# A change to a kernel

A Trainium2 kernel in Tile for eight cores. Each change is traced through the code before it is run; then its result is given, and at the end why.

## The inputs

From the reference program:

~~~python
kernel_name = 'mk_prb_d1_jaxref_r8_4fb7e9'
~~~

The reference program's inputs, by name, type and shape, before any split over the cores:

~~~text
L0_attn_x: bfloat16 [1, 2048, 128]
L0_attn_w_qkv: bfloat16 [3072, 128]
L0_attn_w_fproj: bfloat16 [64, 32]
L0_attn_b_fproj: bfloat16 [64]
L0_attn_w_out: bfloat16 [128, 1024]
L0_attn_b_out: bfloat16 [128]
L0_ffn_w_router: bfloat16 [8, 128]
L0_ffn_w_gate: bfloat16 [256, 128]
L0_ffn_w_down: bfloat16 [8, 128, 256]
~~~

## The kernel

This version passes the check below.

~~~python
import numpy as np
import ml_dtypes
from concourse import mybir
import concourse.bass as bass
from concourse.libnrt import PhysicalAddress
from concourse.replica_groups import get_dma_mask_from_physical, logical_to_physical_core_id
F = mybir.ActivationFunctionType
A = mybir.AluOpType
AX = mybir.AxisListType
BF = mybir.dt.bfloat16
F32 = mybir.dt.float32
N = 2048
D = 128
NT = 16
HD = 64
NE = 8
CAP = 320
EPS = 1e-5
SAFE = 1e25
def input_shard_spec():
    return {}
def _tables():
    bf = ml_dtypes.bfloat16
    pos = (np.arange(128)[None, :] * NT + np.arange(NT)[:, None]).reshape(-1).astype(np.float32)
    freqs = (10000.0 ** (-np.arange(0, HD, 2, dtype=np.float32) / HD)).astype(np.float32)
    ang = (pos[None, :] * freqs[:, None]).astype(np.float64)
    cos = np.repeat(np.cos(ang), 2, axis=0)
    sin = np.repeat(np.sin(ang), 2, axis=0)
    cs = np.stack([np.tile(cos, (2, 1)), np.tile(sin, (2, 1))], axis=1)
    ff = np.arange(1, 17, dtype=np.float64)
    fa = pos[None, :].astype(np.float64) * ff[:, None]
    four = np.concatenate([np.sin(fa), np.cos(fa), np.ones((1, N))], axis=0)
    ident = np.eye(128)
    tri = np.triu(np.ones((128, 128)), 1)
    return cs.astype(bf), four.astype(bf), np.concatenate([ident, tri], axis=1).astype(bf)
def _peers(arm):
    first = arm.logical - arm.logical % 8
    phys = [logical_to_physical_core_id(first + r, arm.node_id_4) for r in range(8)]
    return arm.logical % 8, arm.pa.phys, phys
def kernel(tc, ins, outs):
    nc = tc.nc
    x = ins["L0_attn_x"]
    wqkv = ins["L0_attn_w_qkv"]
    wf = ins["L0_attn_w_fproj"]
    bfp = ins["L0_attn_b_fproj"]
    wout = ins["L0_attn_w_out"]
    bout = ins["L0_attn_b_out"]
    wr = ins["L0_ffn_w_router"]
    wg = ins["L0_ffn_w_gate"]
    wd = ins["L0_ffn_w_down"]
    out = outs[0]
    cs_np, four_np, cm_np = _tables()
    cs_d = nc.inline_tensor(cs_np, name="rope_cs")
    four_d = nc.inline_tensor(four_np, name="fourier")
    cm_d = nc.inline_tensor(cm_np, name="cmats")
    PE, ACT = mybir.EngineType.PE, mybir.EngineType.Activation
    DVE, POOL = mybir.EngineType.DVE, mybir.EngineType.Pool
    with (
        tc.sbuf_pool(name="const", bufs=1) as cp,
        tc.sbuf_pool(name="work", bufs=2) as wk,
        tc.psum_pool(name="ps", bufs=2) as ps,
    ):
        nc.scalar.preload_act_table_set("natural_log_exp_and_others")
        S = [ps.tile([128, 2, 512], F32, tag=f"s{k}", bufs=1, name=f"s{k}") for k in range(3)]
        O = ps.tile([128, 512], F32, tag="o", bufs=1, name="o")
        X = ps.tile([128, 512], F32, tag="x", bufs=1, name="x")
        bank = [X[:]]
        def slot(dt=F32):
            return bank[0] if dt == F32 else bank[0].bitcast(dt)
        xt = cp.tile([128, 9, D], BF, name="xt")
        xb = cp.tile([128, 2, D], BF, name="xb")
        xv = x[0, :, :].rearrange("(p i) d -> p i d", i=NT)
        cm = cp.tile([128, 256], BF, name="cm")
        ident = cm[:, 0:128]
        tri = cm[:, 128:256]
        wqk = cp.tile([128, 3, D], BF, name="wqk")
        cs = cp.tile([128, 2, N], BF, name="cs")
        four = cp.tile([33, N], BF, name="four")
        wfs = cp.tile([64, 32], BF, name="wfs")
        wft = cp.tile([33, 128], BF, name="wft")
        wos = cp.tile([128, 8, D], BF, name="wos")
        wgs = cp.tile([128, 2, D], BF, name="wgs")
        wrs = cp.tile([8, D], BF, name="wrs")
        wds = cp.tile([128, NE, 256], BF, name="wds")
        bo = cp.tile([128, D], BF, name="bo")
        def ldx(c):
            nc.sync.dma_start(out=xt[:, 4 * c : 4 * c + 4, :], in_=xv[:, 4 * c : 4 * c + 4, :])
        def ldcs(c, q=nc.sync):
            q.dma_start(out=cs[:, :, 512 * c : 512 * c + 512], in_=cs_d[:, :, 512 * c : 512 * c + 512])
        ldx(0)
        apid = nc.scalar.partition_id()
        nc.scalar.dma_start(
            out=wqk[:],
            in_=wqkv[:, :].rearrange("(j o) d -> o j d", j=3)[bass.ds(apid * 128, 128), :, :],
        )
        nc.scalar.dma_start(out=xt[:, 8, :], in_=xv[:, bass.ds(apid + 8, 1), :].rearrange("p i d -> p (i d)"))
        ldx(1)
        nc.sync.dma_start(out=cm[:], in_=cm_d[:, :])
        ldcs(0)
        nc.sync.dma_start(out=wfs[:], in_=wf[:, :])
        nc.sync.dma_start(
            out=wft[32:33, :].rearrange("o (r d) -> o r d", r=2),
            in_=bfp[:].unsqueeze(0).unsqueeze(0).to_broadcast([1, 2, 64]),
        )
        nc.sync.dma_start(out=four[:], in_=four_d[:, :])
        ldcs(1)
        ldcs(2)
        ldcs(3)
        nc.sync.dma_start(out=wrs[:], in_=wr[:, :])
        nc.sync.dma_start(out=wgs[:], in_=wg[:, :].rearrange("(a o) d -> o a d", o=128))
        nc.sync.dma_start(out=wds[:], in_=wd[:, :, :].rearrange("e d h -> d e h"))
        spid = nc.sync.partition_id()
        nc.sync.dma_start(out=xb[:], in_=xv[:, bass.ds(spid * 2, 2), :])
        nc.sync.dma_start(out=bo[:], in_=bout[:].unsqueeze(0).to_broadcast([128, D]))
        nc.sync.dma_start(out=wos[:], in_=wout[:, :].rearrange("o (r d) -> o r d", d=128))
        vpid = nc.vector.partition_id()
        epsb = cp.tile([128, 1], F32, name="epsb")
        vaug = cp.tile([128, NT, 2, 65], BF, name="vaug")
        wT = cp.tile([128, 5, 128], BF, name="wT")
        st = cp.tile([128, 9, 6], F32, name="st")
        mv = cp.tile([128, 9, 2], F32, name="mv")
        rstd = cp.tile([128, 9], F32, name="rstd")
        recall = cp.tile([128, NT, 2], F32, name="recall")
        xn = cp.tile([128, 9, D], BF, name="xn")
        xnT = cp.tile([128, N], BF, name="xnT")
        fenc = cp.tile([128, N], BF, name="fenc")
        qT = cp.tile([128, N], BF, name="qT")
        kT = cp.tile([128, N], BF, name="kT")
        recvA = cp.tile([128, 8, 256], BF, name="recvA")
        recvB = cp.tile([128, 8, 544], BF, name="recvB")
        flags = recvB[:, 0, 512:544].rearrange("p (i h) -> p i h", h=2)
        resall = cp.tile([128, 8, 2, D], BF, name="resall")
        res = cp.tile([128, 2, D], BF, name="res")
        base = cp.tile([128, 2, D], F32, name="base")
        woT = cp.tile([128, 8, D], BF, name="woT")
        lgE = cp.tile([128, NT, NE], F32, name="lgE")
        comb = cp.tile([128, NT, NE], F32, name="comb")
        wrT = cp.tile([128, NE], BF, name="wrT")
        wgT = cp.tile([128, 256], BF, name="wgT")
        wdT = cp.tile([128, 2, NE, D], BF, name="wdT")
        ones = cp.tile([128, 1], BF, name="ones")
        nc.vector.memset(epsb[:], EPS)
        nc.vector.memset(ones[:], 1.0)
        nc.gpsimd.memset(vaug[:, :, :, 64:65], 1.0)
        warm = cp.tile([128, 512], BF, name="warm")
        nc.vector.memset(warm[:], 0.0)
        nc.gpsimd.memset(resall[:].rearrange("p r j d -> p (r j d)").bitcast(F32), 0.0)
        nc.gpsimd.memset(recvA[:].rearrange("p r c -> p (r c)").bitcast(F32), 0.0)
        nc.gpsimd.memset(recvB[:].rearrange("p r c -> p (r c)").bitcast(F32), 0.0)
        nc.gpsimd.memset(recvB[:, :, 512:544], 1.0)
        def stats(c):
            for i in range(4 * c, 4 * c + 4):
                nc.vector.bn_stats(st[:, i, :], xt[:, i, :])
            for i in range(4 * c, 4 * c + 4):
                nc.vector.bn_aggr(mv[:, i, :], st[:, i, :])
        def head_weights(tw):
            nc.scalar.copy(wT[:, 0:3, :], tw[:, 0:384].rearrange("p (j d) -> p j d", j=3))
            src = tw[:, 0:256].rearrange("p (g i two) -> p g i two", g=4, two=2)
            dst = wT[:, 3:5, :].rearrange("p j (h two i) -> p (j h) two i", h=2, two=2)
            nc.scalar.mul(dst[:, :, 0, :], src[:, :, :, 1], -1.0)
            nc.scalar.copy(dst[:, :, 1, :], src[:, :, :, 0])
        def rs(i0, i1):
            sl = slice(i0, i1)
            lv = wk.tile([128, i1 - i0], F32, name=f"lv{i1 - i0}")
            nc.scalar.activation(lv[:], mv[:, sl, 1], F.Ln, bias=epsb[:])
            nc.scalar.activation(rstd[:, sl], lv[:], F.Exp, scale=-0.5)
        def norm(i, eng):
            eng.tensor_scalar(
                xn[:, i, :], xt[:, i, :], mv[:, i, 0:1], rstd[:, i : i + 1], op0=A.subtract, op1=A.mult
            )
        def xtr_mm(dst, c):
            for j in range(4):
                nc.tensor.transpose(dst[:, 128 * j : 128 * j + 128], xn[:, 4 * c + j, :], ident)
        def fe_mm(dst, c):
            nc.tensor.matmul(dst, wft[:], four[:, 512 * c : 512 * c + 512], start=True, stop=True)
        def proj(ps_ap, j, sl):
            nc.tensor.matmul(ps_ap, wT[:, j, :], xnT[:, sl], start=True, stop=True)
        def rope_u(c, j, dst):
            sl = slice(256 * c, 256 * c + 256)
            pa = slot()
            proj(pa[:, 0:256], j, sl)
            proj(pa[:, 256:512], 3 + j, sl)
            t1 = wk.tile([128, 2, 256], BF, name="t1")
            nc.vector.tensor_tensor(
                out=t1[:], in0=pa.rearrange("p (a c) -> p a c", a=2), in1=cs[:, :, sl], op=A.mult
            )
            t3 = wk.tile([128, 256], BF, name="t3")
            nc.vector.tensor_tensor(out=t3[:], in0=t1[:, 0, :], in1=fenc[:, sl], op=A.add)
            nc.vector.tensor_tensor(out=dst[:, sl], in0=t3[:], in1=t1[:, 1, :], op=A.add)
        def v_mm(dst, c):
            for j in range(4):
                i = 4 * c + j
                nc.tensor.matmul(
                    dst[:, 128 * j : 128 * j + 128], xnT[:, 128 * i : 128 * i + 128], wT[:, 2, :], start=True, stop=True
                )
        v_done = set()
        def v_out(src, c, copy):
            v_done.add(c)
            copy(vaug[:, 4 * c : 4 * c + 4, :, 0:64], src.rearrange("p (i h d) -> p i h d", i=4, h=2))
        def vproj(c):
            pv = slot()
            v_mm(pv, c)
            v_out(pv, c, nc.vector.tensor_copy)
        def exact():
            with tc.sbuf_pool(name="exact", bufs=1) as ep:
                xa = ep.tile([128, NT, D], BF, name="xa")
                acc = ep.tile([128, NT, D], F32, name="acc")
                w3 = ep.tile([128, 3, D], BF, name="w3")
                qt = ep.tile([128, 128], BF, name="qt")
                wor = ep.tile([128, 128], BF, name="wor")
                fo = ep.tile([128, NT, D], BF, name="fo")
                pe = ep.tile([128, 2, 1024], BF, name="pe")
                pT = ep.tile([128, NT, 128], BF, name="pT")
                on = ep.tile([128, 2, 64], BF, name="on")
                oT = ep.tile([128, 128], BF, name="oTx")
                sm = ep.tile([128, 8], F32, name="sm")
                ht = ep.tile([128, 2, 128], BF, name="ht")
                eg = ep.tile([128, 2, 128], F32, name="eg")
                ye = ep.tile([128, NE, D], F32, name="yx")
                nc.sync.dma_start(out=xa[:], in_=xv)
                with tc.For_i(0, NT, 1) as i:
                    row = bass.ds(i, 1)
                    nc.vector.tensor_copy(qt[:], xnT[:, bass.ds(i * 128, 128)])
                    ph = S[0][:, 0, 0:256].rearrange("p (a t) -> p a t", a=2)
                    for a in range(2):
                        nc.tensor.matmul(
                            ph[:, a, :], wgT[:, 128 * a : 128 * a + 128], qt[:],
                            start=True, stop=True,
                        )
                    nc.scalar.activation(eg[:], ph, F.Exp, scale=-1.0)
                    nc.vector.tensor_scalar(eg[:], eg[:], 1.0, None, op0=A.add)
                    nc.vector.reciprocal(eg[:], eg[:])
                    nc.vector.tensor_tensor(out=ht[:], in0=ph, in1=eg[:], op=A.mult)
                    for g in range(2):
                        for a in range(2):
                            nc.tensor.matmul(
                                S[1][:, g, :], ht[:, a, :],
                                wdT[:, a, 4 * g : 4 * g + 4, :].rearrange("p e d -> p (e d)"),
                                start=(a == 0), stop=(a == 1),
                            )
                    nc.vector.tensor_tensor(
                        out=ye[:], in0=S[1][:].rearrange("p g (e d) -> p (g e) d", d=D),
                        in1=comb[:, row, :].rearrange("p o e -> p (o e)").unsqueeze(2).to_broadcast([128, NE, D]), op=A.mult,
                    )
                    for n in (4, 2, 1):
                        nc.vector.tensor_tensor(out=ye[:, 0:n, :], in0=ye[:, 0:n, :], in1=ye[:, n : 2 * n, :], op=A.add)
                    nc.vector.tensor_tensor(out=acc[:, row, :], in0=xa[:, row, :], in1=bo[:].unsqueeze(1), op=A.add)
                    nc.vector.tensor_tensor(out=acc[:, row, :], in0=acc[:, row, :], in1=ye[:, 0:1, :], op=A.add)
                with tc.For_i(0, 8, 1) as r:
                    nc.sync.dma_start(
                        out=w3[:],
                        in_=wqkv[:, :].rearrange("(j o) d -> o j d", j=3)[bass.ds(r * 128, 128), :, :],
                    )
                    tw = S[2][:].bitcast(BF)[:, 0, :]
                    for j in range(3):
                        nc.tensor.transpose(tw[:, 128 * j : 128 * j + 128], w3[:, j, :], ident)
                    head_weights(tw)
                    nc.vector.tensor_copy(wor[:], woT[:, bass.ds(r, 1), :].rearrange("p o d -> p (o d)"))
                    bank[0] = X[:]
                    for c in range(8):
                        for j, dst in ((0, qT), (1, kT)):
                            rope_u(c, j, dst)
                    for c in range(4):
                        vproj(c)
                    with tc.For_i(0, N, 128) as q:
                        nc.vector.tensor_copy(qt[:], qT[:, bass.ds(q, 128)])
                        for h in range(2):
                            hs = slice(64 * h, 64 * h + 64)
                            for c in range(4):
                                nc.tensor.matmul(
                                    S[c // 2][:, c % 2, :], qt[hs, :], kT[hs, 512 * c : 512 * c + 512],
                                    start=True, stop=True,
                                )
                            for k in range(2):
                                nc.vector.tensor_reduce(
                                    sm[:, k : k + 1], S[k][:].rearrange("p a b -> p (a b)"), axis=AX.X, op=A.max
                                )
                            nc.vector.tensor_tensor(out=sm[:, 2:3], in0=sm[:, 0:1], in1=sm[:, 1:2], op=A.max)
                            nc.vector.tensor_scalar(sm[:, 3:4], sm[:, 2:3], -0.125, None, op0=A.mult)
                            for k in range(2):
                                nc.scalar.activation(
                                    pe[:, k, :], S[k][:].rearrange("p a b -> p (a b)"), F.Exp,
                                    bias=sm[:, 3:4], scale=0.125, accum_out=sm[:, 4 + k : 5 + k],
                                )
                            tp = S[2][:].bitcast(BF).rearrange("p a b -> p (a b)")
                            for t in range(NT):
                                nc.tensor.transpose(
                                    tp[:, 128 * t : 128 * t + 128], pe[:, t // 8, 128 * (t % 8) : 128 * (t % 8) + 128], ident
                                )
                            nc.vector.tensor_copy(pT[:].rearrange("p t q -> p (t q)"), tp)
                            for t in range(NT):
                                nc.tensor.matmul(
                                    O[:, 0:64], pT[:, t, :], vaug[:, t, h, 0:64], start=(t == 0), stop=(t == NT - 1)
                                )
                            nc.vector.tensor_tensor(out=sm[:, 6:7], in0=sm[:, 4:5], in1=sm[:, 5:6], op=A.add)
                            nc.vector.reciprocal(sm[:, 7:8], sm[:, 6:7])
                            nc.vector.tensor_scalar(on[:, h, :], O[:, 0:64], sm[:, 7:8], None, op0=A.mult)
                        to = S[2][:].bitcast(BF)[:, 0, 0:128]
                        nc.tensor.transpose(to, on[:].rearrange("p h d -> p (h d)"), ident)
                        nc.vector.tensor_copy(oT[:], to)
                        nc.tensor.matmul(X[:, 0:128], oT[:], wor[:], start=True, stop=True)
                        row = acc[:].rearrange("p i d -> p (i d)")[:, bass.ds(q, 128)]
                        nc.vector.tensor_tensor(out=row, in0=row, in1=X[:, 0:128], op=A.add)
                nc.vector.tensor_copy(fo[:], acc[:])
                nc.sync.dma_start(out=out[0, :, :].rearrange("(p i) d -> p i d", i=NT), in_=fo[:])
        BLOCKS = [(0, 3), (3, 3), (6, 3), (9, 3), (12, 2), (14, 1), (15, 1)]
        NB = len(BLOCKS)
        with (
            tc.collective(
                replica_groups=[list(range(8))], shared_outs=[recvA[:], recvB[:], resall[:], xnT[:, 1024:2048]], sems=6
            ) as cc,
            tc.manual_schedule(engines={PE, ACT, DVE, POOL}),
        ):
            sem_a, sem_r, sem_b, sem_x = cc.sems[0], cc.sems[1], cc.sems[2:5], cc.sems[5]
            def warmup(dst, n):
                for _ in range(n):
                    nc.tensor.matmul(dst, warm[:, 0:128], warm[:], start=True, stop=True)
            def bn(i):
                nc.vector.bn_stats(st[:, i, :], xt[:, i, :])
            def ag(i):
                nc.vector.bn_aggr(mv[:, i, :], st[:, i, :])
            def tt(out, in0, in1, op):
                nc.vector.tensor_tensor(out=out, in0=in0, in1=in1, op=op)
            warmup(O[:], 8)
            for i in range(4):
                bn(i)
            for i in range(4):
                ag(i)
            rs(0, 4)
            for i in range(4, 7):
                bn(i)
            tw = S[0][:].bitcast(BF)[:, 0, :]
            x1 = S[1][:].bitcast(BF)
            tx, tf = x1[:, 0, :], x1[:, 1, :]
            for j in range(3):
                nc.tensor.transpose(tw[:, 128 * j : 128 * j + 128], wqk[:, j, :], ident)
            nc.tensor.transpose(tf[0:32, 0:64], wfs[:], ident[0:64, 0:64])
            warmup(O[:], 1)
            for i in range(4):
                norm(i, nc.vector)
            head_weights(tw)
            xtr_mm(tx, 0)
            bn(7)
            bn(8)
            nc.vector.tensor_copy(xnT[:, 0:512], tx[:, 0:512])
            for i in range(4, 9):
                ag(i)
            for r in range(2):
                nc.vector.tensor_copy(wft[0:32, 64 * r : 64 * r + 64], tf[0:32, 0:64])
            rs(4, 9)
            pb = S[2]
            pa = S[0]
            proj(pa[:, 0, :], 0, slice(0, 512))
            proj(pb[:, 0, :], 3, slice(0, 512))
            proj(pa[:, 1, :], 1, slice(0, 512))
            proj(pb[:, 1, :], 4, slice(0, 512))
            fe_mm(O[:], 0)
            v_mm(X[:], 0)
            x1 = S[1]
            norm(8, nc.gpsimd)
            warmup(x1[:, 1, :], 2)
            tm8 = x1[:].bitcast(BF)[:, 0, 512:640]
            nc.tensor.transpose(tm8, xn[:, 8, :], ident)
            mine = cp.tile([128, 128], BF, name="mine")
            for i in range(6, 8):
                norm(i, nc.gpsimd)
            qb = wk.tile([128, 512], BF, name="qb", bufs=1)
            kb = wk.tile([128, 512], BF, name="kb", bufs=1)
            nc.scalar.copy(qb[:], pb[:, 0, :])
            nc.scalar.copy(kb[:], pb[:, 1, :])
            nc.scalar.copy(fenc[:, 0:512], O[:])
            v_out(X[:], 0, nc.scalar.copy)
            nc.scalar.copy(mine[:], tm8)
            every = xnT[:, 1024:2048].rearrange("p (r f) -> p r f", r=8)
            n_x = cc.remote_dma_broadcast_einops(every, mine[:], remote_sem=sem_x, repeat="R p f -> S p R f")
            cc.wait_inc(sem_x, n_x, acquire=[xnT[:, 1024:2048]])
            fe_mm(O[:], 1)
            nc.scalar.copy(fenc[:, 512:1024], O[:])
            c1, c2, c3 = (cp.tile([128, 512], BF, name=f"c{k}") for k in range(3))
            d1, d2, d3 = (cp.tile([128, 512], BF, name=f"d{k}") for k in range(3))
            qa, qz, ka, kz = slice(0, 384), slice(384, 512), slice(0, 256), slice(256, 512)
            tt(c1[:, qa], pa[:, 0, qa], cs[:, 0, qa], A.mult)
            tt(d1[:, ka], pa[:, 1, ka], cs[:, 0, ka], A.mult)
            for i in range(4, 6):
                norm(i, nc.vector)
            tt(c2[:, qa], qb[:, qa], cs[:, 1, qa], A.mult)
            tt(d2[:, ka], kb[:, ka], cs[:, 1, ka], A.mult)
            tt(c3[:, qa], c1[:, qa], c2[:, qa], A.add)
            tt(d3[:, ka], d1[:, ka], d2[:, ka], A.add)
            tt(qT[:, qa], c3[:, qa], fenc[:, qa], A.add)
            tt(kT[:, ka], d3[:, ka], fenc[:, ka], A.add)
            tt(d1[:, kz], pa[:, 1, kz], cs[:, 0, kz], A.mult)
            tt(d2[:, kz], kb[:, kz], cs[:, 1, kz], A.mult)
            tt(c1[:, qz], pa[:, 0, qz], cs[:, 0, qz], A.mult)
            tt(d3[:, kz], d1[:, kz], d2[:, kz], A.add)
            tt(c2[:, qz], qb[:, qz], cs[:, 1, qz], A.mult)
            tt(kT[:, kz], d3[:, kz], fenc[:, kz], A.add)
            tx = x1[:].bitcast(BF)[:, 0, :]
            xtr_mm(tx, 1)
            nc.scalar.copy(xnT[:, 512:1024], tx[:, 0:512])
            def rest_of_q():
                tt(c3[:, qz], c1[:, qz], c2[:, qz], A.add)
                tt(qT[:, qz], c3[:, qz], fenc[:, qz], A.add)
            def pieces(n, t):
                at, out = 0, []
                while at < 4:
                    kt, u = divmod(4 * t + at, n)
                    m = min(n - u, 4 - at)
                    out.append((at, kt, u, m))
                    at += m
                return out
            def qk(j):
                b, t = steps[j]
                i0, n = BLOCKS[b]
                s = S[(j + 2) % 3]
                for c, kt, u, m in pieces(n, t):
                    for h in range(2):
                        nc.tensor.matmul(
                            s[:, h, 128 * c : 128 * (c + m)],
                            kT[64 * h : 64 * h + 64, 128 * kt : 128 * kt + 128],
                            qT[64 * h : 64 * h + 64, 128 * (i0 + u) : 128 * (i0 + u + m)],
                            start=True,
                            stop=True,
                        )
                p = wk.tile([128, 2, 512], BF, name="p", bufs=16)
                nc.scalar.activation(p[:], s[:], F.Exp, scale=0.125)
                return p
            def av(b, p, t):
                i0, n = BLOCKS[b]
                for c, kt, u0, m in pieces(n, t):
                    for h in range(2):
                        for u in range(u0, u0 + m):
                            cc0 = 128 * (c + u - u0)
                            nc.tensor.matmul(
                                O[:, 65 * (h * n + u) : 65 * (h * n + u) + 65],
                                p[:, h, cc0 : cc0 + 128],
                                vaug[:, kt, h, :],
                                start=(kt == 0 and u == 0 and h == 0),
                                stop=(kt == NT - 1),
                                skip_group_check=True,
                            )
            def finish_dve(b):
                i0, n = BLOCKS[b]
                rec = recall[:, i0 : i0 + n, :].rearrange("p u h -> p h u")
                on = wk.tile([128, n, 2, 64], BF, name=f"on{n}")
                ov = O[:, 0 : 130 * n].rearrange("p (h u e) -> p h u e", h=2, e=65)
                nc.vector.reciprocal(rec, ov[:, :, :, 64])
                nc.vector.tensor_tensor(
                    out=on[:].rearrange("p u h d -> p h u d"),
                    in0=ov[:, :, :, 0:64],
                    in1=rec.unsqueeze(3).to_broadcast([128, 2, n, 64]),
                    op=A.mult,
                )
                return on
            def guard(i0, n):
                rec = recall[:, i0 : i0 + n, :]
                ge = wk.tile([128, n, 2], F32, name=f"ge{n}")
                nc.vector.tensor_scalar(ge[:], rec, 1.0 / SAFE, None, op0=A.is_ge)
                nc.vector.scalar_tensor_tensor(
                    out=flags[:, i0 : i0 + n, :], in0=rec, scalar=SAFE, in1=ge[:], op0=A.is_le, op1=A.mult
                )
            def finish_pe(b, on):
                i0, n = BLOCKS[b]
                to = slot(BF)
                for u in range(n):
                    nc.tensor.transpose(
                        to[:, 128 * u : 128 * u + 128], on[:, u, :, :].rearrange("p h d -> p (h d)"), ident
                    )
                if b < 4:
                    oT = wk.tile([128, 384], BF, name="oT")
                    dst = oT[:]
                else:
                    c0 = 128 * (i0 - 12)
                    dst = recvB[:, 0, c0 : c0 + 128 * n]
                if b == NB - 1:
                    guard(i0, n)
                nc.vector.tensor_copy(dst, to[:, 0 : 128 * n])
                if b == NB - 2:
                    guard(0, i0 + n)
                for arm in tc.SwitchCoreId([POOL]):
                    me, here, phys = _peers(arm)
                    if b < 4:
                        runs = {}
                        for u in range(n):
                            runs.setdefault((i0 + u) // 2, []).append(u)
                        for to_r, us in runs.items():
                            c0 = 128 * ((i0 + us[0]) % 2)
                            src = oT[:, 128 * us[0] : 128 * us[-1] + 128]
                            dst = recvA[:, me, c0 : c0 + 128 * len(us)]
                            if to_r == me:
                                nc.gpsimd.tensor_copy(dst, src)
                                if us[-1] + i0 == 2 * me + 1:
                                    inc = sum(
                                        get_dma_mask_from_physical(phys[r], here).bit_count()
                                        for r in range(8)
                                        if r != me
                                    )
                                    cc.wait_inc(sem_a, inc * (1 if len(us) == 2 else 2), acquire=[recvA[:]])
                            else:
                                pa = PhysicalAddress.from_phys(phys[to_r], node_id=arm.node_id_4)
                                cc.remote_dma(
                                    dst,
                                    src,
                                    remote_sem=sem_a,
                                    pid=pa.pnc,
                                    routing_id=pa.rid,
                                    dma_engine_mask=get_dma_mask_from_physical(here, phys[to_r]),
                                )
                    elif me == 0:
                        c1 = 544 if b == NB - 1 else c0 + 128 * n
                        inc = sum(get_dma_mask_from_physical(phys[r], here).bit_count() for r in range(1, 8))
                        cc.wait_inc(sem_b[b - 4], inc, acquire=[recvB[:, :, c0:c1]])
                    else:
                        c1 = 544 if b == NB - 1 else c0 + 128 * n
                        pa = PhysicalAddress.from_phys(phys[0], node_id=arm.node_id_4)
                        cc.remote_dma(
                            recvB[:, me, c0:c1],
                            recvB[:, 0, c0:c1],
                            remote_sem=sem_b[b - 4],
                            pid=pa.pnc,
                            routing_id=pa.rid,
                            dma_engine_mask=get_dma_mask_from_physical(here, phys[0]),
                        )
            ov_out = out[0, :, :].rearrange("(p i) d -> p i d", i=NT)
            def project_own():
                pp = slot()
                for u in range(2):
                    for r in range(8):
                        nc.tensor.matmul(
                            pp[:, 128 * u : 128 * u + 128],
                            recvA[:, r, 128 * u : 128 * u + 128],
                            woT[:, r, :],
                            start=(r == 0),
                            stop=(r == 7),
                        )
                nc.vector.tensor_tensor(
                    out=res[:], in0=pp[:, 0:256].rearrange("p (u d) -> p u d", u=2), in1=base[:], op=A.add
                )
                for arm in tc.SwitchCoreId([POOL]):
                    me, here, phys = _peers(arm)
                    if me == 0:
                        nc.gpsimd.tensor_copy(resall[:, 0, :, :], res[:])
                        inc = sum(get_dma_mask_from_physical(phys[r], here).bit_count() for r in range(1, 8))
                        cc.wait_inc(sem_r, inc, acquire=[resall[:]])
                    else:
                        pa = PhysicalAddress.from_phys(phys[0], node_id=arm.node_id_4)
                        cc.remote_dma(
                            resall[:, me, :, :],
                            res[:],
                            remote_sem=sem_r,
                            pid=pa.pnc,
                            routing_id=pa.rid,
                            dma_engine_mask=get_dma_mask_from_physical(here, phys[0]),
                        )
                nc.sync.dma_start(out=ov_out[:, 0:12, :], in_=resall[:, 0:6, :, :].rearrange("p r j d -> p (r j) d"))
            def project(b):
                i0, n = BLOCKS[b]
                c0 = 128 * (i0 - 12)
                pp = slot()
                for u in range(n):
                    for r in range(8):
                        nc.tensor.matmul(
                            pp[:, 128 * u : 128 * u + 128],
                            recvB[:, r, c0 + 128 * u : c0 + 128 * u + 128],
                            woT[:, r, :],
                            start=(r == 0),
                            stop=(r == 7),
                        )
                fo = wk.tile([128, n, D], BF, name=f"fo{n}")
                nc.vector.tensor_tensor(
                    out=fo[:],
                    in0=pp[:, 0 : 128 * n].rearrange("p (u d) -> p u d", u=n),
                    in1=resall[:].rearrange("p r j d -> p (r j) d")[:, i0 : i0 + n, :],
                    op=A.add,
                )
                nc.sync.dma_start(out=ov_out[:, i0 : i0 + n, :], in_=fo[:])
            rt = {}
            def r_weights():
                tr = slot(BF)
                nc.tensor.transpose(tr[:, 0:8], wrs[:], ident[0:8, 0:8])
                for a in range(2):
                    nc.tensor.transpose(tr[:, 128 + 128 * a : 256 + 128 * a], wgs[:, a, :], ident)
                nc.vector.tensor_copy(wrT[:], tr[:, 0:8])
                nc.vector.tensor_copy(wgT[:], tr[:, 128:384])
            lg = cp.tile([128, NT, NE], F32, name="lg")
            mx = [cp.tile([128, NT], F32, name=f"m{k}") for k in range(2)]
            sel = cp.tile([128, NT, NE], BF, name="sel")
            eqs = [cp.tile([128, NT, NE], BF, name=f"eq{k}") for k in range(2)]
            rank = cp.tile([128, NE], BF, name="rank")
            for e in range(NE):
                nc.gpsimd.memset(rank[:, e : e + 1], float(NE - e))
            lg2 = cp.tile([128, NT, NE], F32, name="lg2")
            fmx = [cp.tile([128, NT], BF, name=f"fm{k}") for k in range(2)]
            def first_max(k, cur):
                eq, bc = eqs[k], [128, NT, NE]
                tt(eq[:], cur[:], mx[k][:].unsqueeze(2).to_broadcast(bc), A.is_ge)
                tt(eq[:], eq[:], rank[:].unsqueeze(1).to_broadcast(bc), A.mult)
                nc.vector.tensor_reduce(fmx[k][:], eq[:], axis=AX.X, op=A.max)
                tt(eq[:], eq[:], fmx[k][:].unsqueeze(2).to_broadcast(bc), A.is_equal)
            def r_logits():
                pl = slot()
                for i in range(NT):
                    nc.tensor.matmul(
                        pl[:, 8 * i : 8 * i + 8], xnT[:, 128 * i : 128 * i + 128], wrT[:], start=True, stop=True
                    )
                nc.vector.tensor_copy(lg[:], pl[:, 0:128].rearrange("p (i e) -> p i e", e=NE))
            def r_first():
                nc.vector.tensor_reduce(mx[0][:], lg[:], axis=AX.X, op=A.max)
                tt(lgE[:], lg[:], mx[0][:].unsqueeze(2).to_broadcast([128, NT, NE]), A.subtract)
                first_max(0, lg)
            def r_second():
                nc.scalar.activation(lgE[:], lgE[:], F.Exp)
                nc.vector.scalar_tensor_tensor(
                    out=lg2[:], in0=eqs[0][:], scalar=-1e30, in1=lg[:], op0=A.mult, op1=A.add
                )
                nc.vector.tensor_reduce(mx[1][:], lg2[:], axis=AX.X, op=A.max)
                first_max(1, lg2)
            def r_sum():
                nc.gpsimd.tensor_tensor(out=sel[:], in0=eqs[0][:], in1=eqs[1][:], op=A.add)
                inc = cp.tile([128, NT, NE], BF, name="inc")
                nc.gpsimd.memset(inc[:, 0, :], 0.0)
                for i in range(1, NT):
                    nc.gpsimd.tensor_tensor(out=inc[:, i, :], in0=inc[:, i - 1, :], in1=sel[:, i - 1, :], op=A.add)
                tot = cp.tile([128, NE], BF, name="tot")
                nc.gpsimd.tensor_tensor(out=tot[:], in0=inc[:, NT - 1, :], in1=sel[:, NT - 1, :], op=A.add)
                rt["v"] = (tot, inc, sel)
            def r_place():
                tot, inc, sel = rt["v"]
                pq = slot()
                nc.tensor.matmul(pq[:, 0:8], tri, tot[:], start=True, stop=True)
                room = cp.tile([128, NE], F32, name="room")
                nc.vector.tensor_copy(room[:], pq[:, 0:8])
                posn = cp.tile([128, NT, NE], F32, name="posn")
                nc.vector.tensor_tensor(
                    out=posn[:], in0=inc[:], in1=room[:].unsqueeze(1).to_broadcast([128, NT, NE]), op=A.add
                )
                nc.vector.scalar_tensor_tensor(
                    out=posn[:], in0=posn[:], scalar=float(CAP), in1=sel[:], op0=A.is_lt, op1=A.mult
                )
                gsum = cp.tile([128, NT], F32, name="gsum")
                nc.vector.tensor_reduce(gsum[:], lgE[:], axis=AX.X, op=A.add)
                nc.vector.tensor_tensor(out=comb[:], in0=lgE[:], in1=posn[:], op=A.mult)
                ksum = cp.tile([128, NT], F32, name="ksum")
                nc.vector.tensor_reduce(ksum[:], comb[:], axis=AX.X, op=A.add)
                nc.vector.scalar_tensor_tensor(
                    out=ksum[:], in0=gsum[:], scalar=1e-6, in1=ksum[:], op0=A.mult, op1=A.add
                )
                nc.vector.reciprocal(ksum[:], ksum[:])
                nc.vector.tensor_tensor(
                    out=comb[:], in0=comb[:], in1=ksum[:].unsqueeze(2).to_broadcast([128, NT, NE]), op=A.mult
                )
            def f_wd(g):
                td = slot(BF)
                for k in range(8):
                    a, e = k % 2, 4 * g + k // 2
                    nc.tensor.transpose(td[:, 128 * k : 128 * k + 128], wds[:, e, 128 * a : 128 * a + 128], ident)
                nc.vector.tensor_copy(
                    wdT[:, :, 4 * g : 4 * g + 4, :], td.rearrange("p (e a d) -> p a e d", a=2, d=128)
                )
            hT = cp.tile([128, 2, 256], BF, name="hT")
            co = cp.tile([128, 2, NE], F32, name="co")
            sg = cp.tile([128, 512], F32, name="sg")
            hs = cp.tile([128, 512], F32, name="hs")
            xo = cp.tile([128, 256], BF, name="xo")
            hid = []
            def f_hidden():
                ph = slot()
                for a in range(2):
                    nc.tensor.matmul(
                        ph[:, 256 * a : 256 * a + 256], wgT[:, 128 * a : 128 * a + 128], xo[:], start=True, stop=True
                    )
                hid.append(ph)
            def f_exp():
                ph = hid[0]
                nc.scalar.activation(sg[:], ph, F.Exp, scale=-1.0)
                nc.vector.tensor_copy(hs[:], ph)
            def f_silu(k):
                sl = slice(128 * k, 128 * k + 128)
                if k == 0:
                    nc.vector.tensor_scalar(sg[:], sg[:], 1.0, None, op0=A.add)
                nc.vector.reciprocal(sg[:, sl], sg[:, sl])
                nc.gpsimd.tensor_tensor(
                    out=hT[:].rearrange("p a t -> p (a t)")[:, sl], in0=hs[:, sl], in1=sg[:, sl], op=A.mult
                )
            def f_own():
                nc.vector.tensor_copy(xo[:], xnT[:, bass.ds(vpid * 256, 256)])
                nc.gpsimd.tensor_tensor(
                    out=base[:], in0=xb[:], in1=bo[:].unsqueeze(1).to_broadcast([128, 2, D]), op=A.add
                )
            ye = [cp.tile([128, NE, D], F32, name=f"ye{j}") for j in range(2)]
            def f_down(j, g):
                if j == 0 and g == 0:
                    nc.vector.tensor_copy(co[:], comb[:, bass.ds(vpid * 2, 2), :])
                py = slot()
                for a in range(2):
                    nc.tensor.matmul(
                        py,
                        hT[:, a, 128 * j : 128 * j + 128],
                        wdT[:, a, 4 * g : 4 * g + 4, :].rearrange("p e d -> p (e d)"),
                        start=(a == 0),
                        stop=(a == 1),
                    )
                y = ye[j]
                nc.vector.tensor_tensor(
                    out=y[:, 4 * g : 4 * g + 4, :],
                    in0=py.rearrange("p (e d) -> p e d", d=D),
                    in1=co[:, j, 4 * g : 4 * g + 4].unsqueeze(2).to_broadcast([128, 4, D]),
                    op=A.mult,
                )
                if g == 1:
                    for n in (4, 2, 1):
                        nc.gpsimd.tensor_tensor(out=y[:, 0:n, :], in0=y[:, 0:n, :], in1=y[:, n : 2 * n, :], op=A.add)
                    nc.gpsimd.tensor_tensor(out=base[:, j, :], in0=base[:, j, :], in1=y[:, 0, :], op=A.add)
            def wo():
                tq = slot(BF)
                for r in range(8):
                    nc.tensor.transpose(tq[:, 128 * r : 128 * r + 128], wos[:, r, :], ident)
                nc.vector.tensor_copy(woT[:].rearrange("p r d -> p (r d)"), tq)
            def fe_late(c):
                pf = slot()
                fe_mm(pf, c)
                nc.vector.tensor_copy(fenc[:, 512 * c : 512 * c + 512], pf)
            steps = [(b, t) for h in range(4) for b in range(2) for t in range(3 * h, 3 * h + 3)]
            steps += [(b, t) for b in range(2, NB) for t in range(4 * BLOCKS[b][1])]
            where = {s: k for k, s in enumerate(steps)}
            av_order = sorted(steps)
            NS = len(steps)
            tm = {}
            LAT = 220
            pe, act, dve, xfree, ofree = 0, 0, 1150, 480, 0
            mode = 0
            end = []
            p_of = {}
            n_av = 0
            units, chains = [], []
            def ux(f, cost, evac, more=0, ready=lambda: 0, sets=None, then=None, gives=None):
                units.append((f, cost, evac, more, ready, sets, then, gives))
            def ch(f, cost, ready, sets=None, lat=0):
                chains.append((f, cost, ready, sets, lat))
            def ev(*names, lat=0):
                return lambda: max(tm.get(n, 10**9) for n in names) + lat
            def rope_x(c, j, dst, *ready):
                ux(lambda: rope_u(c, j, dst), 270, 600, 650, ev(*ready) if ready else (lambda: 0), gives=(j, c))
            def q1():
                rope_u(2, 0, qT)
                rest_of_q()
            ux(q1, 270, 600, 1050, gives=(0, 2))
            rope_x(2, 1, kT)
            rope_x(3, 1, kT)
            have = {(0, 0): 0, (1, 0): 0, (1, 1): 1150}
            ux(lambda: vproj(1), 270, 600)
            ux(lambda: fe_late(2), 270, 600, sets=("fe2", 0), gives=("fe", 2))
            tm["x"] = 5000
            rope_x(4, 1, kT, "x", "fe2")
            rope_x(5, 1, kT, "x", "fe2")
            ux(lambda: vproj(2), 270, 600, ready=ev("x"))
            ux(lambda: fe_late(3), 270, 600, sets=("fe3", 0), gives=("fe", 3))
            rope_x(6, 1, kT, "x", "fe3")
            rope_x(7, 1, kT, "x", "fe3")
            ux(lambda: vproj(3), 270, 600, ready=ev("x"))
            ux(r_weights, 200, 500, sets=("rw", 0))
            rope_x(3, 0, qT)
            rope_x(4, 0, qT, "x", "fe2")
            ux(r_logits, 530, 200, ready=ev("x", "rw"), sets=("lg", 0))
            ch(r_first, 1500, ev("lg"), "first")
            ch(r_second, 1900, ev("first"), "second")
            ch(r_sum, 0, ev("second"), "sum", 5500)
            ch(f_own, 250, ev("x"), "own")
            ux(f_hidden, 270, 600, ready=ev("own", "rw"), sets=("hid", 0), then=f_exp)
            ch(lambda: f_silu(0), 1350, ev("hid"))
            for k in range(1, 4):
                ch(lambda k=k: f_silu(k), 870, ev("hid"), f"silu{k}", 700)
            rope_x(5, 0, qT, "x", "fe2")
            ux(r_place, 30, 100, 2200, ready=ev("sum"), sets=("place", 0))
            ux(lambda: f_wd(0), 530, 600, sets=("wd0", 0))
            ux(lambda: f_wd(1), 530, 600, sets=("wd1", 0))
            rope_x(6, 0, qT, "x", "fe3")
            rope_x(7, 0, qT, "x", "fe3")
            ux(wo, 530, 600, sets=("wo", 0))
            for j in range(2):
                for g in range(2):
                    ux(lambda j=j, g=g: f_down(j, g), 530, 600, 80, ready=ev("place", "silu3", "wd0", "wd1"),
                       sets=("down", 4500))
            ux(project_own, 530, 400, ready=ev("down", "fin3", "wo"))
            bank[0] = X[:]
            log = []
            def on_pe(cost, scores, at=0):
                nonlocal pe, mode
                pe = max(pe, at) + cost + (110 if mode != scores else 0)
                mode = scores
            def needs(j):
                if j >= NS:
                    return set()
                b, t = steps[j]
                ps_ = pieces(BLOCKS[b][1], t)
                need = {(1, kt // 2) for _, kt, _, _ in ps_}
                need |= {(0, (BLOCKS[b][0] + u + k) // 2) for _, _, u, m in ps_ for k in range(m)}
                need |= {("fe", c // 2) for _, c in need if c > 3}
                need.discard((0, 1))
                return need
            def qk_ready(j):
                if j >= NS:
                    return 10**9
                return max([have.get(n, 10**9) for n in needs(j)] + [end[j - 3] + LAT if j > 2 else 0])
            def b_of(j):
                return steps[j][0]
            def do_qk():
                nonlocal act
                j = len(end)
                on_pe(265, 1, qk_ready(j))
                p_of[steps[j]] = qk(j)
                if pe + LAT > act + 50:
                    log.append(("GAP", j, pe + LAT - act))
                act = max(act, pe + LAT) + 904
                end.append(act)
            def av_ready():
                if n_av == NS:
                    return 10**9
                b, t = s = av_order[n_av]
                if where[s] >= len(end) or any(kt // 4 not in v_done for _, kt, _, _ in pieces(BLOCKS[b][1], t)):
                    return 10**9
                return max(end[where[s]] + LAT, ofree if t == 0 else 0)
            def do_av():
                nonlocal n_av, dve, ofree
                b, t = s = av_order[n_av]
                on_pe(265, 0)
                av(b, p_of.pop(s), t)
                n_av += 1
                if t == 4 * BLOCKS[b][1] - 1:
                    on = finish_dve(b)
                    dve = max(dve, pe + LAT) + 750
                    ofree = dve + LAT
                    units.insert(
                        0, (lambda: finish_pe(b, on), 30 * 3, 350, 0, lambda at=ofree: at, (f"fin{b}", 3000), None, f"F{b}")
                    )
            def do_unit(k):
                nonlocal dve, xfree, act
                f, cost, evac, more, ready, sets, then, gives = units.pop(k)
                f()
                on_pe(cost, 0)
                if then is f_exp:
                    act = max(act, pe + LAT) + 478
                    then()
                    dve = max(dve, act + LAT)
                dve = max(dve, pe + LAT) + evac
                xfree = dve + LAT
                dve += more
                have[gives] = dve + LAT
                if sets:
                    tm[sets[0]] = dve + LAT + sets[1]
            def do_chain(k):
                nonlocal dve
                f, cost, ready, sets, lat = chains.pop(k)
                f()
                dve = max(dve, pe) + cost
                if sets:
                    tm[sets] = dve + lat
            def filler():
                for _ in range(3):
                    nc.tensor.matmul(
                        O[:, 390:512], warm[:, 0:128], warm[:, 0:122], start=False, stop=True, skip_group_check=True
                    )
            while len(end) < NS:
                j = len(end)
                for k, c in enumerate(chains):
                    left = 99 if n_av == NS else 4 * BLOCKS[av_order[n_av][0]][1] - av_order[n_av][1]
                    if c[2]() <= pe and dve <= pe + 100 and (left > 3 or c[1] == 0):
                        do_chain(k)
                        break
                ready = qk_ready(j)
                late = (end[-1] if end else 0) - LAT - 265
                pair = qk_ready(j + 1) <= max(pe, ready) + 265 + 300
                due = max(late - 265 * pair, ready)
                if due <= pe:
                    do_qk()
                    if pair:
                        do_qk()
                    continue
                soon = set().union(*(needs(i) for i in range(j, j + 5))) - set(have)
                k = next((k for k, u in enumerate(units) if u[4]() <= pe and u[7] in soon), None)
                rush = k is not None
                if not rush:
                    k = next((k for k, u in enumerate(units) if u[4]() <= pe), None)
                if (
                    k is not None
                    and xfree <= pe + 50
                    and (rush or (dve <= pe + 500 and pe + units[k][1] < due + 150))
                ):
                    log.append(("X", len(end), units[k][7] or units[k][0].__code__.co_names[:1], pe, dve, due))
                    do_unit(k)
                elif pe + 265 < due + 50 and av_ready() <= pe + 50:
                    do_av()
                elif due - pe > 400 and pe > ofree and mode == 0 and pe > 3000:
                    filler()
                    pe += 200
                else:
                    pe += min(100, due - pe)
            print("END", pe, act, dve, n_av, len(units), [u[7] for u in units], len(chains))
            while n_av < NS or units:
                if n_av < NS:
                    do_av()
                while units:
                    do_unit(0)
            print(*log, sep="\n")
            for b in range(4, NB):
                bank[0] = S[(b + 1) % 3][:, 0, :]
                project(b)
            pg = S[1]
            nc.tensor.matmul(pg[0:1, 0, 0:256], ones[:], recvB[:, :, 512:544], start=True, stop=True)
            low = cp.tile([1, 1], F32, name="low")
            bad = cp.tile([1, 1], mybir.dt.int32, name="bad")
            nc.vector.tensor_reduce(low[:], pg[0:1, 0, 0:256], axis=AX.X, op=A.min)
            nc.vector.tensor_scalar(bad[:], low[:], 127.5, None, op0=A.is_lt)
        unsafe = nc.values_load(bad[0:1, 0:1], min_val=0, max_val=1)
        with tc.If(unsafe > 0):
            exact()
~~~

## The check

Each version is built for the chip and then run in the instruction-level simulator with its race detector on. The run must end, and the outputs must be finite and agree with the reference within bounds. A version can fail by a data race, a semaphore race, a deadlock, NaN or inf, wrong values, a read of memory that it has not written, or a refusal by the build. The simulator fills memory that was never written with NaN and refuses most reads of bytes that still belong to an earlier tile. Tile gives a tile its slot at its first write; tiles of one tag take their slots in the order in which the code first writes them, while other ready work may be reordered; a deadlock over slots is found when the kernel is built. The race detector takes semaphore waits and drains, with what follows from them, as order. Queue order serves between TensorE's matmuls and transposes, except in the row-tile case below; on another engine it does not order a compute instruction's write after an earlier compute instruction's read, whatever the distance. It also counts as data races, when nothing orders them, two engines on one PSUM bank and 32-partition quadrant, reads included; two matmuls from different row tiles of one tiling mode into one bank and quadrant; and two Pool instructions in which different Q7 cores both read or both write the same 16 partitions, the cores being counted from each operand's start partition. A wait on an engine's compute instruction covers its earlier compute instructions. Most reads of SBUF or PSUM bytes last written under another tensor's name are refused, padding included.

## Change 1, to the kernel above

~~~diff
--- before.py
+++ after.py
@@ -428,17 +428,19 @@
             def av(b, p, t):
                 i0, n = BLOCKS[b]
                 for c, kt, u0, m in pieces(n, t):
-                    for h in range(2):
-                        for u in range(u0, u0 + m):
-                            cc0 = 128 * (c + u - u0)
-                            nc.tensor.matmul(
-                                O[:, 65 * (h * n + u) : 65 * (h * n + u) + 65],
-                                p[:, h, cc0 : cc0 + 128],
-                                vaug[:, kt, h, :],
-                                start=(kt == 0 and u == 0 and h == 0),
-                                stop=(kt == NT - 1),
-                                skip_group_check=True,
-                            )
+                    for u in range(u0, u0 + m):
+                        cc0 = 128 * (c + u - u0)
+                        for flip in range(2):
+                            for h in range(2):
+                                half = slice(64 * (h ^ flip), 64 * (h ^ flip) + 64)
+                                nc.tensor.matmul(
+                                    O[:, 65 * (h * n + u) : 65 * (h * n + u) + 65],
+                                    p[half, h, cc0 : cc0 + 128],
+                                    vaug[half, kt, h, :],
+                                    start=(kt == 0 and u == 0 and h == 0 and flip == 0),
+                                    stop=(kt == NT - 1 and flip == 1),
+                                    skip_group_check=True,
+                                )
             def finish_dve(b):
                 i0, n = BLOCKS[b]
                 rec = recall[:, i0 : i0 + n, :].rearrange("p u h -> p h u")
~~~

### Trace

1. The diff has one hunk, in `av`. The loop over `h` outside `u` becomes `u`, then `flip`, then `h`. The stationary operand `p[:, h, cc0 : cc0 + 128]` becomes `p[half, h, ...]`, and the moving operand `vaug[:, kt, h, :]` becomes `vaug[half, kt, h, :]`, with `half = slice(64 * (h ^ flip), 64 * (h ^ flip) + 64)`. The output slice in `O` is unchanged. `start` gains `flip == 0` and `stop` gains `flip == 1`. Touched: PSUM tile `O` (one bank, 512 fp32), the SBUF tiles `p` (tag p, 16 slots) and `vaug`. No semaphore, shape or pool line changes.

2. Loop by hand, first trip: b=0, t=0, BLOCKS[0]=(0,3), so n=3. `pieces(3,0)` starts with at=0: divmod(0,3)=(0,0), m=min(3,4)=3, giving (0,0,0,3). Then at=3: divmod(3,3)=(1,0), m=min(3,1)=1, giving (3,1,0,1). For c=0, kt=0, u=0, cc0=0 the four matmuls are:
 - flip 0, h 0: partitions 0-63, into O[:, 0:65], start true.
 - flip 0, h 1: partitions 64-127, into O[:, 195:260], start false.
 - flip 1, h 0: partitions 64-127, into O[:, 0:65], start false.
 - flip 1, h 1: partitions 0-63, into O[:, 195:260], start false.
 For each (u,h) the two halves cover all 128 key rows once.

3. Is the accumulation flag logic still right? The only start in block 0 is the very first matmul. It clears the bits over the whole 2 KiB bank and all four quadrants, because the output has 128 partitions. The h=1 matmul then meets clear bits at columns 195:260 and overwrites; its flip 1 partner adds. The same holds for u=1 (65:130 and 260:325) and u=2 (130:195 and 325:390), since no second start occurs before kt=15. The later piece with kt=1, u=0 adds. Executed one after another, the sums would match the 128-row contraction up to fp32 rounding.

4. Middle trip: b=4, BLOCKS[4]=(12,2), t=3. at=0: divmod(12,2)=(6,0), m=2; at=2: divmod(14,2)=(7,0), m=2. The condition kt==0 is false, so nothing starts. The outputs are at 65*(2h+u), ending at 260. Last trip: b=6, n=1, t=3 gives kt 12 to 15 with m=1 each; `stop` is true at kt=15, flip 1, for both h. On the chip `last_mm` changes nothing, and `skip_group_check=True` stays on every one of these matmuls. Flags give no failure.

5. Are the 64-row operands legal? `p[half, ...]` and `vaug[half, ...]` start at the same partition, 0 or 64, with K=64, M=128 and N=65. Both are bf16. `qk` already has operands of this form: `kT[64 * h : 64 * h + 64, ...]` against `qT[64 * h : ...]`. The output starts at partition 0 and stays inside one bank: the highest column is 390 of 512. Legal start partitions and sizes leave no ground for a refusal.

6. Are all the bytes written first? `p` is written whole by `nc.scalar.activation(p[:], s[:], F.Exp, scale=0.125)`. `vaug` columns 0:64 come from `v_out`, whose `copy` covers all 128 partitions, and column 64 from `nc.gpsimd.memset(vaug[:, :, :, 64:65], 1.0)`. `do_av` runs only for kt//4 in `v_done`, so the copy is traced before the read. Reading half the partitions needs no new writer.

7. What row tile does each matmul occupy? The row tile follows the SBUF start partition: rows 0-63 of the array for half 0, rows 64-127 for half 1. All four matmuls of step 2 use one tiling mode, 64 rows by 128 columns. The first and second are therefore in different row tiles, and both write `O` on partitions 0-127. The columns differ (0:65 against 195:260), but the bank is the same 2 KiB and all four quadrants coincide. The PSUM page in the Trainium skill states that two TensorE writes from different row tiles of one mode into one bank and quadrant collide, and that software must keep them apart, with silicon raising error 1004 for wider outputs.

8. Does something order the pair? Between the first and second matmul the code holds only the inner `for h` step: no wait, no drain, no instruction of another engine whose result the second needs. Both read the same `p`, already waited for, and the same `vaug`. Tile places semaphores between engines, but gives two TensorE instructions queue order alone. The check accepts queue order between TensorE instructions except across row tiles. The pair is thus unordered.

9. Might the second and third be safe instead? Matmul two (half 1) and three (half 1) share a row tile, so queue order serves there. Matmul four (half 0) follows three (half 1): again different tiles, same bank. Matmul one against three is worse: both accumulate into the identical columns 0:65 from different row tiles, with nothing between them but matmul two. Each `(u, kt)` has such crossings, so no schedule avoids them.

10. How does `qk` escape the same conflict? It writes `s[:, h, 128 * c : ...]` where `S[k]` is `[128, 2, 512]` fp32, so h=0 goes to one bank and h=1 to the next. Row tile 0 and row tile 64 never share a bank within one `s`. That separation is absent in `O`, which is a single bank. A reuse of `S` by the next `qk` keeps the same tile-to-bank pairing.

11. What of the neighbours of `av`? `filler` writes O[:, 390:512] with 128-row operands and no start, so it belongs to another tiling mode and does not alter the finding. `finish_dve` reads `O` after its TensorE writers; Tile still makes VectorE wait for that cross-engine dependency. The `steps` order and the number of `p` tiles live are unchanged, so slot pressure brings no deadlock. No semaphore count in `cc` depends on the matmuls.

12. Weighing: operands, flags, reads and arithmetic hold. The fault is the unordered pair of row-tile writes into the bank of `O`, met at the first `av` call, at its first two matmuls, on every core and schedule. Wrong sums could only follow from that same conflict. The forecast is a data race, a PSUM bank conflict between two TensorE instructions.

Verdict before the run: it fails with a data race (chance of passing: 4 in 100).

### Result

The version failed with a data race.

~~~text
concourse.bass_interp.WorkerRaceCondition: Worker process crashed during simulation: 1 (exit code 1), 2 (exit code 1), 3 (exit code 1), 4 (exit code 1), 5 (exit code 1), 6 (exit code 1), 7 (exit code 1), 8 (exit code 1)
Worker 1 raised bass_rust.PsumBankConflict: PSUM bank conflict (core 0): PE WRITE(o_107) and the earlier PE WRITE(o_107) both use PSUM bank 6, partitions 0-31, and nothing orders them: the earlier instruction is PE instruction #98 and engine PE is only synchronized with PE instructions through #76. PSUM collision: two Tensor Engine matmuls from different row tiles (stationary operands at SBUF partitions 0 and 64, tiling mode 64x128) write the same PSUM bank quadrant (partitions 0-127 and 0-127) without ordering. The PE array runs different row tiles of one tiling mode concurrently; on trn2 thi [cut]
Prior Instruction I-341 :  PE Matmult out=[dt.float32@o_107_set:[[512, 128], [1, 65]]] in=[dt.bfloat16@vaug_147_set:[[2080, 64], [1, 65]], dt.bfloat16@p_318_set:[[1024, 64], [1, 128]]] start_tensor_calc=True stop_tensor_calc=False tile_size=(64, 128) tile_position=(0, 0) ldweights=False  layer=timed_kernel
Current Instruction I-342 :  PE Matmult out=[dt.float32@o_107_set+195:[[512, 128], [1, 65]]] in=[dt.bfloat16@vaug_147_set+133185:[[2080, 64], [1, 65]], dt.bfloat16@p_318_set+66048:[[1024, 64], [1, 128]]] start_tensor_calc=False stop_tensor_calc=False tile_size=(64, 128) tile_position=(64, 0) ldweights=False  layer=timed_kernel
Prior Instruction Traceback:
File "kernel.py", line 894, in kernel
do_av()
File "kernel.py", line 829, in do_av
av(b, p_of.pop(s), t)
File "kernel.py", line 436, in av
nc.tensor.matmul(
~~~

## Trying a fix

Step 7 found this fault. I-341 is its flip 0, h 0 matmul at tile_position (0, 0), I-342 its h 1 matmul at (64, 0), offset 195; both write o_107 in PSUM bank 6. PE is synchronized only through #76, before #98. Each half needs its own bank.

~~~diff
--- before.py
+++ after.py
@@ -413,5 +413,5 @@
                 b, t = steps[j]
                 i0, n = BLOCKS[b]
-                s = S[(j + 2) % 3]
+                s = S[2 - 2 * (j % 2)]
                 for c, kt, u, m in pieces(n, t):
                     for h in range(2):
@@ -434,17 +434,21 @@
                             for h in range(2):
                                 half = slice(64 * (h ^ flip), 64 * (h ^ flip) + 64)
+                                acc = S[1][:, 0, :] if h ^ flip else O[:]
                                 nc.tensor.matmul(
-                                    O[:, 65 * (h * n + u) : 65 * (h * n + u) + 65],
+                                    acc[:, 65 * (h * n + u) : 65 * (h * n + u) + 65],
                                     p[half, h, cc0 : cc0 + 128],
                                     vaug[half, kt, h, :],
-                                    start=(kt == 0 and u == 0 and h == 0 and flip == 0),
-                                    stop=(kt == NT - 1 and flip == 1),
+                                    start=(kt == 0 and u == 0 and flip == 0),
+                                    stop=(kt == NT - 1),
                                     skip_group_check=True,
                                 )
+            osum = cp.tile([128, 390], F32, name="osum")
             def finish_dve(b):
                 i0, n = BLOCKS[b]
                 rec = recall[:, i0 : i0 + n, :].rearrange("p u h -> p h u")
                 on = wk.tile([128, n, 2, 64], BF, name=f"on{n}")
-                ov = O[:, 0 : 130 * n].rearrange("p (h u e) -> p h u e", h=2, e=65)
+                nc.vector.tensor_copy(osum[:, 0 : 130 * n], S[1][:, 0, 0 : 130 * n])
+                tt(osum[:, 0 : 130 * n], osum[:, 0 : 130 * n], O[:, 0 : 130 * n], A.add)
+                ov = osum[:, 0 : 130 * n].rearrange("p (h u e) -> p h u e", h=2, e=65)
                 nc.vector.reciprocal(rec, ov[:, :, :, 64])
                 nc.vector.tensor_tensor(
~~~

Row tile 0 now writes only O and row tile 64 only bank 0 of S[1]; each bank starts once per block. qk alternates S[2] and S[0], so Tile's waits on the exponentials replace the third buffer, with program order unchanged. VectorE adds the halves with one PSUM input per instruction. osum costs 1560 bytes per partition, which should fit. The remaining risk is an unforeseen conflict between tiling modes. Chance of passing: 86 in 100.

The patched version passed the check.

The run confirms that one bank per half cures the race; the patched version was not run on a chip. Both halves still run. It gives up the third score buffer, while `qk_ready` still plans with `end[j - 3]`. "Each half needs its own bank" is too strong: a wait between the halves would also order them. "Row tile 0 now writes only O" holds within `av`: `qk` writes `S` from both tiles.

## Why change 1 failed

The deciding rule is in the check and on the Trainium skill's PSUM page: queue order does not serve between matmuls of different row tiles of one tiling mode in one bank and quadrant. Before the change every matmul of `av` used all 128 rows, so no two lay in different row tiles.

The fault is one that a chip would meet: that page measured error 1004 for such writes at four or more fp32 columns, and these have 65. This kernel on a chip: not run.

The trace in hindsight. The forecast was right, and steps 7 and 8 decided it. The printed instructions match step 2's slices and step 12's "first two matmuls".

One sentence is too strong. Step 6 says that `do_av` runs only for `kt//4` in `v_done`, but the closing loop `while n_av < NS or units` calls `do_av()` without `av_ready`. The versions that passed trace these calls in the same order, so the copies did come first; only the reason given falls short, and the verdict is untouched.

The result settles step 8's question whether anything orders the pair, and that of step 5, since the build accepted the 64-row operands. The second crossing of step 9, matmul one against three, was not run to a report because the first pair stopped the run; in the patched version those two write different banks. Wrong sums were not observed in the failing version.

To carry over. When matmuls use only part of the partitions, as when a contraction is split into halves, check that two from different row tiles of one tiling mode, here at partitions 0 and 64, do not write one PSUM bank and quadrant without a wait. Disjoint columns and TensorE queue order do not protect them.
